# A change to a kernel

A Trainium2 kernel in raw Bass. Each change is traced through the code before it is run; then its result is given, and at the end why.

## The inputs

From the reference program:

~~~python
kernel_name = 'mk_decoder_preln_d1_seqx_r8_ae37d6'
~~~

The reference program's inputs, by name, type and shape:

~~~text
x: float32 [32, 64, 512]
ctx_4096: float32 [32, 64, 512]
L0_attn_qkv_w: float32 [12288, 512]
L0_attn_out_w: float32 [512, 4096]
L0_attn_gate_w: float32 [4096, 512]
L0_attn_norm_w: float32 [4096]
L0_xattn_Wq: float32 [64, 64]
L0_xattn_bq: float32 [64]
L0_xattn_Wk: float32 [64, 64]
L0_xattn_bk: float32 [64]
L0_xattn_Wv: float32 [64, 64]
L0_xattn_bv: float32 [64]
L0_ffn_identity: float32 [512, 512]
~~~

## The kernel

This version passes the check below. Parts that the changes do not touch are left out, as marked.

~~~python
from collections import namedtuple
from contextlib import ExitStack
import numpy as np
import concourse.bass as bass
from concourse import mybir
from concourse.alu_op_type import AluOpType as ALU
ACT = mybir.ActivationFunctionType
AX = mybir.AxisListType
F32 = mybir.dt.float32
F32R = mybir.dt.float32r
P = 128
B, SEQ, D = 32, 64, 512
TOKENS = B * SEQ
TILES = TOKENS // P
CH = D // P
# ... lines 16 to 35 left out
class Cross:
    def __init__(self, nc, sb, home, sem, bank, x1, ident, x, ctx_in, eye_in, consts):
        self.nc, self.bank, self.x1, self.ident = nc, bank, x1, ident
# ... lines 39 to 46 left out
        self.minus_max, self.row_sum, self.row_inv = (sb(n, [P, 2, CH, 2]) for n in ("minus_max", "row_sum", "row_inv"))
        self.stats, self.mv = sb("stats2", [P, 2, 6]), sb("mv2", [P, 2, 2])
        self.rstd, self.shift = sb("rstd2", [P, 2]), sb("shift", [P, 2])
        prob_0 = home("prob_0", [P, 2, CH, D])
        self.q_hi, self.q_lo, self.k_hi = (home(n, [P, 2, D], F32R) for n in ("q_hi", "q_lo", "k_hi"))
        prob_1 = home("prob_1", [P, 2, CH, D])
        self.prob = prob_0, prob_1
        self.k_lo = home("k_lo", [P, 2, D], F32R)
        self.v = home("v2", [P, 2, CH, P])
        home("room", [P, 2 * D])
        self.xr = home("xr", [P, TILES, D])
        self.eye = home("eye", [P, CH, D])
        self.homes = (2 * 2 * CH + 3 * 2 + 2 + 2 + 2 + TILES + CH) * D
        self.xn2, self.scale = self.spare[:, 0:D], self.spare[:, D:2 * D]
# ... lines 61 to 63 left out
        names = """consts_landed summed ms_ready rrms_ready x1_ready eye_landed
            qk_mm q_hi_ready k_hi_ready q_ready k_ready s_mm max_ready exp_ready inv_ready v_mm v_ready
            ln2_stats ln2_var ln2_eps ln2_root ln2_rstd xn2_ready
            ln3_stats ln3_var ln3_eps ln3_root ln3_rstd xn3_ready""".split()
        self.S = {n: sem("b_" + n) for n in names}
# ... lines 69 to 80 left out
    def inv_root(self, pool, n, i, t):
        S, rstd = self.S, self.rstd[:, i:i + 1]
        pool.wait_ge(S[f"ln{n}_var"], t + 1)
        self.nc.gpsimd.tensor_scalar(rstd, self.mv[:, i, 1:2], EPS, None, ALU.add).then_inc(S[f"ln{n}_eps"], 1)
# ... lines 85 to 89 left out
    def q_high(self, act, t, at):
        act.wait_ge(self.S["qk_mm"], t + 1)
        self.nc.scalar.activation(self.q_hi[:, t % 2], self.bank[:, at], ACT.Identity,
                                  bias=self.bias[:, 0:1]).then_inc(self.S["q_hi_ready"], 1)
    def k_high(self, act, t, at):
        act.wait_ge(self.S["qk_mm"], t + 1)
        self.nc.scalar.activation(self.k_hi[:, t % 2], self.bank[:, at], ACT.Identity,
                                  bias=self.bias[:, 1:2]).then_inc(self.S["k_hi_ready"], 1)
    def exps(self, act, t, j, i, at):
        act.wait_ge(self.S["max_ready"], t * CH + (j + 1))
        self.nc.scalar.activation(self.prob[t % 2][:, i, j], self.bank[:, at], ACT.Exp,
                                  bias=self.minus_max[:, t % 2, j, i:i + 1],
                                  accum_out=self.row_sum[:, t % 2, j, i:i + 1]).then_inc(self.S["exp_ready"], 1)
    def normed(self, act, n, i, t, dst):
        act.wait_ge(self.S[f"ln{n}_rstd"], t + 1)
        self.nc.scalar.activation(dst, self.x1[:, t], ACT.Identity, bias=self.shift[:, i:i + 1],
                                  scale=self.rstd[:, i:i + 1]).then_inc(self.S[f"xn{n}_ready"], 1)
    def mean_squares(self, dve, half, at):
        tiles = slice(half * HT, (half + 1) * HT)
        dve.wait_ge(self.S["summed"], half + 1)
        self.nc.vector.tensor_scalar(self.ms[:, tiles], self.bank[:, at, tiles], 1.0 / (HEADS * HD), EPS, ALU.mult,
                                     ALU.add).then_inc(self.S["ms_ready"], 1)
    def row_max(self, dve, t, j, pair):
        dve.wait_ge(self.S["s_mm"], t * CH + (j + 1))
# ... lines 114 to 121 left out
    def q_low(self, dve, t, at):
        dve.wait_ge(self.S["q_hi_ready"], t + 1)
        self.nc.vector.scalar_tensor_tensor(out=self.q_lo[:, t % 2], in0=self.bank[:, at], scalar=self.bias[:, 0:1],
                                            in1=self.q_hi[:, t % 2].bitcast(F32), op0=ALU.add, op1=ALU.subtract)\
            .then_inc(self.S["q_ready"], 1)
    def k_low(self, dve, t, at):
        dve.wait_ge(self.S["k_hi_ready"], t + 1)
        self.nc.vector.scalar_tensor_tensor(out=self.k_lo[:, t % 2], in0=self.bank[:, at], scalar=self.bias[:, 1:2],
                                            in1=self.k_hi[:, t % 2].bitcast(F32), op0=ALU.add, op1=ALU.subtract)\
            .then_inc(self.S["k_ready"], 1)
    def inverse(self, dve, t):
        dve.wait_ge(self.S["exp_ready"], 2 * CH * (t + 1))
        self.nc.vector.reciprocal(self.row_inv[:, t % 2], self.row_sum[:, t % 2]).then_inc(self.S["inv_ready"], 1)
    def make_x1(self, dve, t):
# ... lines 136 to 139 left out
        self.nc.vector.scalar_tensor_tensor(out=self.x1[:, t], in0=self.x1[:, t], scalar=self.rrms[:, t:t + 1],
                                            in1=self.xr[:, t], op0=ALU.mult, op1=ALU.add)\
            .then_inc(self.S["x1_ready"], 1)
        dve.wait_ge(self.S["x1_ready"], t + 1)
    def layernorm(self, dve, n, i, t):
        self.nc.vector.bn_stats(self.stats[:, i], self.x1[:, t]).then_inc(self.S[f"ln{n}_stats"], 1)
        dve.wait_ge(self.S[f"ln{n}_stats"], t + 1)
        self.nc.vector.bn_aggr(self.mv[:, i], self.stats[:, i]).then_inc(self.S[f"ln{n}_var"], 1)
    def keep_values(self, dve, t, at):
        dve.wait_ge(self.S["v_mm"], t + 1)
        self.nc.vector.tensor_copy(self.v[:, t % 2], self.bank[:, at].rearrange("p (c n) -> p c n", c=CH))\
            .then_inc(self.S["v_ready"], 1)
# ... lines 152 to 170 left out
    def values(self, pe, t, at):
        pe.wait_ge(self.S["xn2_ready"], t + 1)
        for c in range(CH):
            s = slice(c * P, (c + 1) * P)
            m = self.nc.tensor.matmul(self.bank[:, at, s], self.xn2[:, s], self.wv[:, :], start=True, stop=True)
        m.then_inc(self.S["v_mm"], 1)
def decoder_layer(nc, x, ctx_in, w_pairs, w_out, norm_w, decay, ident_in, wq_in, wk_in, wv_in, bq_in, bk_in,
                  bv_in, eye_in, out):
    with ExitStack() as both:
        def sb(stack, name, shape, dt=F32):
            return stack.enter_context(nc.sbuf_tensor(name, shape, dt))
        def sem(name):
            return both.enter_context(nc.semaphore(name))
        bank = both.enter_context(nc.psum_tensor("bank", [P, 8, 512], F32))
        attn_acc = sb(both, "attn_acc", [P, TILES, D])
        sq_acc = sb(both, "sq_acc", [P, TOKENS])
        ident = sb(both, "ident", [P, P])
        ones = sb(both, "ones", [P, 2])
        with ExitStack() as early:
            cross = Cross(nc, lambda name, shape, dt=F32: sb(both, name, shape, dt),
                          lambda name, shape, dt=F32: sb(early, name, shape, dt), sem, bank, attn_acc, ident, x, ctx_in,
                          eye_in, (wq_in, wk_in, wv_in, bq_in, bk_in, bv_in))
        first = attention(nc, sb, sem, bank, attn_acc, sq_acc, ident, ones, cross, x, w_pairs, w_out, norm_w, decay,
                          ident_in)
        second = cross_and_ffn(nc, sb, sem, bank, attn_acc, ident, cross, out)
# ... lines 196 to 216 left out
def attention(nc, sb, sem, bank, attn_acc, sq_acc, ident, ones, cross, x, w_pairs, w_out, norm_w, decay, ident_in):
    with ExitStack() as own:
# ... lines 219 to 254 left out
        VA, VB, QK0, QK1, G01, QK2, QK3, G23 = range(8)
        SILU = {VA: 0, VB: 1, QK0: 2, QK1: 3, QK2: 4, QK3: 5}
# ... lines 257 to 279 left out
        def at(d, n):
            return type(d) is int and d == n
        def count(half, d, per, more):
            return d * per + (half * QUADS * per + more)
        def normed(half, p):
            return [attn_acc[:, half * HT + p + TT * row, c * 2 * P:(c + 1) * 2 * P] for row in range(2) for c in range(2)]
# ... lines 286 to 289 left out
        def piece(half, p, r):
            b11, b21, b12, b22 = normed(half, p)
            t1, t2, t3, t4n = summed(p)
            return ((b11, b21), (b22, t1), (t2, t3), (t4n,))[r]
        def whole(*tiles):
            return tuple((p, r) for p in tiles for r in range(4))
        WITH_VALUES = whole(2)[:3], whole(2)[3:] + whole(3)[:2], whole(3)[2:]
# ... lines 297 to 307 left out
        def result(call, i, k):
            if call in (VA, VB):
                p = 0 if call == VA else 2
                return v[:, k, p:p + 2, i * 2 * P:(i + 1) * 2 * P]
            return gate[:, i, k] if call in (G01, G23) else qk[:, i, k]
        def shaped(call, ap):
            return ap.rearrange("p (t n) -> p t n", t=2) if call in (VA, VB) else ap
# ... lines 315 to 319 left out
        def before(half, d):
            return None if half == 0 and at(d, 0) else (half, d - 1) if not at(d, 0) else (half - 1, LAST)
        def after(half, d):
            return None if half == 1 and at(d, LAST) else (half, d + 1) if not at(d, LAST) else (half + 1, 0)
        def sync(sp):
            def load(raw, src, landed):
                sp.dma_start(raw[:, 0:4], src.rearrange("p (r n) -> p r n", r=4)).then_inc(landed, 16)
            sp.dma_start(ident[:, :], ident_in).then_inc(const_landed, 16)
# ... lines 328 to 338 left out
            def body(half, d):
# ... lines 340 to 342 left out
                if half == 0 and at(d, 0):
# ... lines 344 to 358 left out
                load(raw1, w_pairs[following[1], VA], raw1_landed)
# ... lines 360 to 387 left out
        def gpsimd(pool):
# ... lines 389 to 391 left out
            def inv_roots(cols, n, nth):
                pool.wait_ge(var_ready, n)
                nc.gpsimd.tensor_scalar(rstd[:, cols], mv[:, cols, 1], EPS, None, ALU.add).then_inc(eps_added, 1)
# ... lines 395 to 397 left out
            def token_sums(half, p):
                n = (half * TT + p) * 4
                b11, b21, b12, b22 = normed(half, p)
# ... lines 401 to 404 left out
                nc.gpsimd.tensor_tensor(t1, b12, b11, ALU.subtract).then_inc(t_made, 1)
                nc.gpsimd.tensor_tensor(t3, b22, b12, ALU.subtract).then_inc(t_made, 1)
                pool.wait_ge(t_made, n + 1)
                nc.gpsimd.tensor_tensor(t2, b22, t1, ALU.subtract).then_inc(t_made, 1)
                pool.wait_ge(t_made, n + 3)
                nc.gpsimd.tensor_tensor(t4n, b21, t2, ALU.subtract).then_inc(t_made, 1)
            def mix(raw, done, n):
                nc.gpsimd.tensor_tensor(raw[:, S1], raw[:, S3], raw[:, A22], ALU.add).then_inc(done, 1)
                pool.wait_ge(done, n + 1)
                nc.gpsimd.tensor_tensor(raw[:, S2], raw[:, S1], raw[:, A11], ALU.subtract).then_inc(done, 1)
                nc.gpsimd.tensor_tensor(raw[:, S3], raw[:, A11], raw[:, S3], ALU.subtract).then_inc(done, 1)
                pool.wait_ge(done, n + 2)
                nc.gpsimd.tensor_tensor(raw[:, S4], raw[:, A12], raw[:, S2], ALU.subtract).then_inc(done, 1)
# ... lines 418 to 427 left out
            def squares(half, d, s):
                for b in range(2):
                    pool.wait_ge(sq_made, count(half, d, 8, 4 * s + 2 * b + 2))
                    for h in range(HG):
                        acc = sq_acc[:, (half * 2 + b) * BT:(half * 2 + b + 1) * BT]
                        if at(d, 0) and s == 0 and h == 0:
                            nc.gpsimd.tensor_copy(acc, sq[:, b, h]).then_inc(sq_added, 1)
                        else:
                            pool.wait_ge(sq_added, count(half, d, 8, 4 * s + b * HG + h))
                            nc.gpsimd.tensor_tensor(acc, acc, sq[:, b, h], ALU.add).then_inc(sq_added, 1)
            def body(half, d):
                following = after(half, d)
                if half == 0 and at(d, 0):
                    mix0(half, d, 1)
                    last_block(half, d, VA)
                    mix1(half, d, 1, 2)
                else:
                    mix1(half, d, 1, 2)
                    last_block(half, d, VA)
# ... lines 447 to 451 left out
                if half == 0 and at(d, LAST):
# ... lines 453 to 459 left out
                if half == 0 and at(d, LAST):
# ... lines 461 to 464 left out
                if half == 0 and at(d, LAST):
# ... lines 466 to 469 left out
                if half == 0 and at(d, LAST):
# ... lines 471 to 473 left out
                if half == 0 and at(d, LAST):
# ... lines 475 to 493 left out
        def scalar(act):
            def cut(dst, raw, part, done):
                s = slice(0, 4) if part == 0 else slice(4, 7)
                nc.scalar.activation(dst[:, s], raw[:, s], ACT.Copy).then_inc(done, 1)
# ... lines 498 to 522 left out
            def cut_out(half, d, s):
                last = s == 1 and half == 1 and at(d, LAST)
# ... lines 525 to 527 left out
                for h in range(HG):
                    i = nc.scalar.activation(wo_hi[:, h], raw1[:, 2 * h:2 * h + 2].rearrange("p r n -> p (r n)"),
                                             ACT.Copy, scale=normw[:, bass.ds(d * 2 * HG + (s * HG + h), 1)])
                i.then_inc(hi_o, 1)
            def snapshot(half, d, call, dst, nth):
                act.wait_ge(p_mm, count(half, d, 56, 7 * call + (1, 3, 4)[nth]))
                nc.scalar.activation(dst, shaped(call, bank[:, (CHAIN, CHAIN, THIRD)[nth]]),
                                     ACT.Copy).then_inc(snapped, 1)
# ... lines 536 to 575 left out
            def square(half, d, s, b):
                if b == 0:
                    act.wait_ge(c22_ready, count(half, d, 6, (4, 6)[s]))
                if s or before(half, d):
                    act.wait_ge(sq_added, count(half, d, 8, 4 * s + 2 * b - 2))
                for top in range(2):
                    act.wait_ge(pv_mm, count(half, d, 8, 4 * s + 2 * b + top + 1))
                    nc.scalar.activation(by_tokens(sq[:, b], top), y_part(b, top), ACT.Square).then_inc(sq_made, 1)
            def y_high(half, d, s, b):
                if b == 1:
                    act.wait_ge(out_mm, count(half, d, 16, 8 * s + TT))
                for top in range(2):
                    act.wait_ge(y_made, count(half, d, 8, 4 * s + 2 * b + top + 1))
                    nc.scalar.activation(by_tokens(y_hi, top), y_part(b, top), ACT.Copy).then_inc(y_hi_ready, 1)
            def turned_hi(half, pieces):
                for p, r in pieces:
                    act.wait_ge(x_turned, (half * TT + p) * 4 + r + 1)
                    nc.scalar.activation(x_part(x_hi, r, p), turned_part(half, p, r), ACT.Copy).then_inc(x_hi_ready, 1)
            def weighted(half, d, s):
                square(half, d, s, 0)
                y_high(half, d, s, 0)
                square(half, d, s, 1)
            def body(half, d):
                previous, following = before(half, d), after(half, d)
                if at(d, 0):
                    project(half, d, VA, *(lambda i=i: turned_hi(half, WITH_VALUES[i]) for i in range(3)))
                    for part in range(2):
                        cut_qk0(half, d, part)
                else:
                    project(half, d, VA, lambda: cut_qk0(half, d, 0), lambda: cut_qk0(half, d, 1))
                project(half, d, VB)
                if previous:
                    y_high(*previous, 1, 1)
# ... lines 609 to 616 left out
                weighted(half, d, 0)
# ... lines 618 to 620 left out
                y_high(half, d, 0, 1)
                project(half, d, QK3)
                if following:
                    for part in range(2):
                        cut_va(*following, part)
                    for part in range(2):
                        cut_vb(*following, part)
# ... lines 628 to 636 stand in the diff
                    for j in range(CH):
                        for i in range(2):
# ... lines 639 to 648 stand in the diff
            nc.scalar.activation(sigmoid_set[:, :], ones[:, 0:1], ACT.Sigmoid)
            for part in range(2):
                cut_va(0, 0, part)
            for part in range(2):
                cut_vb(0, 0, part)
            turned_hi(0, whole(0, 1))
            act.wait_ge(normw_landed, 16)
# ... lines 656 to 660 left out
        def vector(dve):
            def cut(lo, hi, raw, part, done):
                s = slice(0, 4) if part == 0 else slice(4, 7)
                nc.vector.tensor_tensor(lo[:, s], raw[:, s], hi[:, s].bitcast(F32), ALU.subtract).then_inc(done, 1)
# ... lines 665 to 673 left out
            def cut_out(half, d, s):
                dve.wait_ge(hi_o, count(half, d, 2, s + 1))
                for h in range(HG):
                    i = nc.vector.scalar_tensor_tensor(
                        out=wo_lo[:, h], in0=raw1[:, 2 * h:2 * h + 2].rearrange("p r n -> p (r n)"),
                        scalar=normw[:, bass.ds(d * 2 * HG + (s * HG + h), 1)], in1=wo_hi[:, h].bitcast(F32),
                        op0=ALU.mult, op1=ALU.subtract)
                i.then_inc(w_o, 1)
            def add_snapshot(half, d, call, dst, src, nth):
                dve.wait_ge(p_mm, count(half, d, 56, 7 * call + (2, 5, 6)[nth]))
                dve.wait_ge(snapped, count(half, d, 24, 3 * call + (1, 3, 2)[nth]))
                nc.vector.tensor_tensor(dst, shaped(call, bank[:, (SECOND, CHAIN, THIRD)[nth]]), src,
                                        ALU.add).then_inc(c_added, 1)
# ... lines 687 to 713 left out
            def gated(half, d, s, b):
                dve.wait_ge(c_sig, count(half, d, 32, 4 * (G01, G23)[s] + 4))
                for top in range(2):
                    dve.wait_ge(sq_made, count(half, d, 8, 4 * s + 2 * b + top + 1))
                    y = y_part(b, top)
                    nc.vector.tensor_tensor(y, y, by_tokens(gate[:, :, b], top), ALU.mult).then_inc(y_made, 1)
            def y_low(half, d, s, b):
                for top in range(2):
                    dve.wait_ge(y_hi_ready, count(half, d, 8, 4 * s + 2 * b + top + 1))
                    nc.vector.tensor_tensor(by_tokens(y_lo, top), y_part(b, top), by_tokens(y_hi, top).bitcast(F32),
                                            ALU.subtract).then_inc(y_ready, 1)
            def weighted(half, d, s):
                gated(half, d, s, 0)
                y_low(half, d, s, 0)
                gated(half, d, s, 1)
            def add_out(half, d, s, i):
                dve.wait_ge(out_mm, count(half, d, 16, 8 * s + i + 1))
                acc = attn_acc[:, half * HT + i]
                if at(d, 0) and s == 0:
                    nc.vector.tensor_copy(acc, bank[:, out_bank(i)]).then_inc(out_added, 1)
                else:
                    nc.vector.tensor_tensor(acc, acc, bank[:, out_bank(i)], ALU.add)\
                        .then_inc(out_added, 1)
# ... lines 737 to 744 left out
            def normalise(half, p):
                dve.wait_ge(rstd_ready, p + 1 if half == 0 else TT + 1)
                for t in (p, p + TT):
                    nc.vector.tensor_scalar(attn_acc[:, half * HT + t], attn_acc[:, half * HT + t],
                                            mv[:, t, 0:1], rstd[:, t:t + 1], ALU.subtract,
                                            ALU.mult).then_inc(xn_ready, 1)
            def turned_lo(half, pieces):
                for p, r in pieces:
                    dve.wait_ge(x_hi_ready, (half * TT + p) * 4 + r + 1)
                    nc.vector.tensor_tensor(x_part(x_lo, r, p), turned_part(half, p, r),
                                            x_part(x_hi, r, p).bitcast(F32), ALU.subtract).then_inc(x_ready, 1)
            def body(half, d):
                previous, following = before(half, d), after(half, d)
                turning = half == 1 and at(d, 0)
                before_turning = half == 0 and at(d, LAST)
                if at(d, 0):
                    project(half, d, VA, lambda: turned_lo(half, WITH_VALUES[0] + WITH_VALUES[1]),
                            lambda: turned_lo(half, WITH_VALUES[2]))
                    for part in range(2):
                        cut_c(half, d, 0, part)
                else:
                    project(half, d, VA, lambda: cut_c(half, d, 0, 0))
                    cut_c(half, d, 0, 1)
                if previous:
                    for i in ((2,) if turning else (0, 1)):
                        add_out(*previous, 1, i)
# ... lines 771 to 774 left out
                if previous:
                    for i in ((3,) if turning else (2, 3)):
                        add_out(*previous, 1, i)
                    y_low(*previous, 1, 1)
# ... lines 779 to 782 left out
                for i in range(2):
                    if previous:
                        add_out(*previous, 1, TT + i)
# ... lines 786 to 790 left out
                for i in range(2):
                    cut_c(half, d, 1, i)
                    if previous:
                        add_out(*previous, 1, TT + 2 + i)
# ... lines 795 to 800 left out
                weighted(half, d, 0)
# ... lines 802 to 806 left out
                add_out(half, d, 0, 0)
                cut_a(half, d, 2, 1)
                add_out(half, d, 0, 1)
                decay_scores(half, d, 1, 0)
                for i in range(2):
                    cut_c(half, d, 2, i)
                    add_out(half, d, 0, 2 + i)
                y_low(half, d, 0, 1)
                project(half, d, QK3)
                for i in range(TT):
                    if following:
                        (cut_a, cut_b)[i // 2](*following, 0, i % 2)
                    add_out(half, d, 0, TT + i)
                if not following:
                    cross.make_x1(dve, 0)
                    cross.layernorm(dve, 2, 0, 0)
                decay_scores(half, d, 1, 1)
                if before_turning:
                    normalise(1, 2)
# ... lines 826 to 840 stand in the diff
                    for i in range(2, TT):
                        add_out(half, d, 1, i)
                    y_low(half, d, 1, 1)
# ... lines 844 to 849 stand in the diff
                    for i in range(TT + 2, HT):
# ... lines 851 to 860 stand in the diff
            normalise(0, 0)
            for part in range(2):
                cut_a(0, 0, 0, part)
            normalise(0, 1)
            statistics(0, (2, 2 + TT), 4)
            for part in range(2):
                cut_b(0, 0, 0, part)
            turned_lo(0, whole(0, 1))
# ... lines 869 to 876 left out
        def tensor(pe):
# ... lines 878 to 886 left out
            def project(half, d, call, w):
                for n, (a, b, to, part) in enumerate(PRODUCTS):
# ... lines 889 to 891 left out
                        nc.tensor.matmul(bank[:, to], w_hi[w][:, a, s], x_hi[:, b, c],
                                         start=part in ("first", "only") and c == 0, stop=False,
                                         skip_group_check=True)
                        nc.tensor.matmul(bank[:, to], w_hi[w][:, a, s], x_lo[:, b, c], start=False, stop=False,
                                         skip_group_check=True)
                        i = nc.tensor.matmul(bank[:, to], w_lo[w][:, a, s], x_hi[:, b, c], start=False,
                                             stop=part in ("last", "only") and c == 1, skip_group_check=True)
# ... lines 899 to 906 stand in the diff
                        s = slice(p * P, (p + 1) * P)
                        dst = bank[:, to, j * 2 * P:(j + 1) * 2 * P]
                        for c in range(2):
                            nc.tensor.matmul(dst, x_hi[:, b, c, s], v_hi[c][:, a],
                                             start=part in ("first", "only") and c == 0 and j == 0, stop=False,
                                             skip_group_check=True)
                            nc.tensor.matmul(dst, x_hi[:, b, c, s], v_lo[c][:, a], start=False, stop=False,
# ... lines 914 to 947 left out
            def turn(half, pieces):
                for p, r in pieces:
                    n = half * TT + p
                    if r == 0:
                        pe.wait_ge(xn_ready, 2 * n + 2)
                    else:
                        pe.wait_ge(t_made, 4 * n + (1, 3, 4)[r - 1])
                    order = 4 * (p - 2) + r
                    if half == 1 and p >= 2 and order >= 3:
                        pe.wait_ge(x_ready, 4 * n + r - 2)
                    elif half == 1 and p >= 2 and order < 2:
                        pe.wait_ge(out_added, count(0, LAST, 16, 9 + order))
                    elif p:
                        pe.wait_ge(x_ready, 4 * n - 3 + (r if half == 0 or p < 2 else 3))
                    for j, block in enumerate(piece(half, p, r)):
                        for c in range(2):
                            to = (2 * j + c) * P
                            k = nc.tensor.transpose(bank[:, turn_bank(half, p, r), to:to + P],
                                                    block[:, c * P:(c + 1) * P], ident[:, :])
                    k.then_inc(x_turned, 1)
# ... lines 968 to 983 left out
            def values(half, d):
                previous = before(half, d)
                turning = half == 1 and at(d, 0)
                if at(d, 0):
                    pe.wait_ge(x_ready, 16 * half + 8)
                else:
                    pe.wait_ge(c_added, count(half, d, 24, 0))
                    pe.wait_ge(c_sig, count(half, d, 32, 0))
                pe.wait_ge(w_a, count(half, d, 6, 2))
                pe.wait_ge(w_b, count(half, d, 4, 2))
                project_v(half, d, VA)
                if at(d, 0):
                    pe.wait_ge(x_ready, 16 * half + 16)
                if previous:
                    rest_out(*previous, 1, (2,) if turning else (0, 1))
                pe.wait_ge(silu_ready, count(half, d, 18, 3))
                project_v(half, d, VB)
                if previous:
                    rest_out(*previous, 1, (3,) if turning else (2, 3))
            def rest(half, d):
# ... lines 1004 to 1046 left out
                if half == 0 and at(d, LAST):
                    pe.wait_ge(c_added, count(half, d, 24, 24))
                    pe.wait_ge(c_sig, count(half, d, 32, 32))
                    turn(1, whole(0))
                    rest_out(half, d, 1, (0,))
                    turn(1, whole(1))
                    rest_out(half, d, 1, (1,))
                if not following:
                    pe.wait_ge(cross.S["consts_landed"], 16 * 6)
# ... lines 1056 to 1062 stand in the diff
                    pe.wait_ge(cross.S["exp_ready"], 2)
                    cross.scores(pe, 0, 2, early_pair[0])
                    rest_out(half, d, 1, (4, 5))
                    pe.wait_ge(cross.S["exp_ready"], 4)
                    cross.scores(pe, 0, 3, early_pair[1])
                    rest_out(half, d, 1, (6, 7))
# ... lines 1069 to 1075 stand in the diff
            turn(0, whole(0, 1))
            for half in range(2):
                values(half, 0)
                rest(half, 0)
                values(half, 1)
                with nc.Fori(1, LAST, engines=[pe.engine], hint_back_edge=True) as d:
                    rest(half, d)
                    values(half, d + 1)
                rest(half, LAST)
        return Programs(sync, gpsimd, scalar, vector, tensor)
def cross_and_ffn(nc, sb, sem, bank, x1, ident, cross, out):
    with ExitStack() as own:
        sb(own, "homes", [P, cross.homes])
        probT = sb(own, "probT", [P, CH, 2, D])
        xn3 = sb(own, "xn3", [P, D])
        xn3_hi = sb(own, "xn3_hi", [P, CH, P], F32R)
        xn3_lo = sb(own, "xn3_lo", [P, CH, P], F32R)
        eye_hi = sb(own, "eye_hi", [P, CH, D], F32R)
        eye_lo = sb(own, "eye_lo", [P, CH, D], F32R)
        prob, v, eye, scale, xn2, row_inv = cross.prob, cross.v, cross.eye, cross.scale, cross.xn2, cross.row_inv
        names = """eye_hi_cut eye_cut turned probT_a_ready probT_b_ready scale_mm scale_ready pv_mm scaled x2_ready
            xn3_turned xn3_hi_ready xn3_lo_ready ffn_mm out_ready stored""".split()
        S = {n: sem("c_" + n) for n in names} | cross.S
        out_t = out.rearrange("b s d -> (b s) d").rearrange("(t p) d -> t p d", p=P)
# ... lines 1100 to 1105 stand in the diff
                    sp.wait_ge(S["qk_mm"], t + 1)
                    cross.load_ctx(sp, t + 2)
                if t >= 2:
                    sp.wait_ge(S["out_ready"], t - 1)
                    sp.dma_start(out_t[t - 2], x1[:, t - 2]).then_inc(S["stored"], 16)
            for t in range(PAIRS - 2, PAIRS):
                sp.wait_ge(S["out_ready"], t + 1)
                sp.dma_start(out_t[t], x1[:, t]).then_inc(S["stored"], 16)
            sp.wait_ge(S["stored"], 16 * PAIRS)
        def gpsimd(pool):
            cross.inverse_rms(pool, 1)
            for t in range(PAIRS):
                if t:
                    cross.inv_root(pool, 3, 1, t - 1)
                if t + 2 < PAIRS:
                    cross.inv_root(pool, 2, 0, t + 2)
            cross.inv_root(pool, 3, 1, PAIRS - 1)
        def scalar(act):
            def keep_turned(t, c):
                act.wait_ge(S["turned"], t * CH + (c + 1))
                nc.scalar.activation(probT[:, c, 0], bank[:, PT], ACT.Copy).then_inc(S["probT_a_ready"], 1)
            def keep_scale(t):
                act.wait_ge(S["scale_mm"], t + 1)
                nc.scalar.activation(scale[:, :], bank[:, MISC], ACT.Copy).then_inc(S["scale_ready"], 1)
            def xn3_high(t):
                act.wait_ge(S["xn3_turned"], t + 1)
                nc.scalar.activation(xn3_hi[:, :, :], bank[:, MISC].rearrange("p (c n) -> p c n", c=CH),
                                     ACT.Copy).then_inc(S["xn3_hi_ready"], 1)
# ... lines 1134 to 1139 stand in the diff
                    cross.k_high(act, t + 2, KEYS)
                    cross.q_high(act, t + 2, MISC)
# ... lines 1142 to 1150 stand in the diff
                if t + 1 < PAIRS:
                    cross.exps(act, t + 1, 0, 1, 1)
                    cross.exps(act, t + 1, 1, 0, 2)
                keep_turned(t, 2)
                if t + 1 < PAIRS:
                    cross.exps(act, t + 1, 1, 1, 3)
# ... lines 1157 to 1165 stand in the diff
                if t + 1 < PAIRS:
                    cross.exps(act, t + 1, 3, 0, 2)
                    cross.exps(act, t + 1, 3, 1, 3)
                if t + 2 < PAIRS:
# ... lines 1170 to 1176 stand in the diff
                nc.vector.tensor_copy(probT[:, c, 1], bank[:, PT + 1]).then_inc(S["probT_b_ready"], 1)
            def add_cross(t):
                dve.wait_ge(S["pv_mm"], t + 1)
                dve.wait_ge(S["scale_ready"], t + 1)
                nc.vector.tensor_tensor(scale[:, :], bank[:, OUT], scale[:, :], ALU.mult)\
                    .then_inc(S["scaled"], 1)
                dve.wait_ge(S["scaled"], t + 1)
                nc.vector.scalar_tensor_tensor(out=x1[:, t], in0=scale[:, :], scalar=cross.bias[:, 2:3],
                                               in1=x1[:, t], op0=ALU.add, op1=ALU.add)\
                    .then_inc(S["x2_ready"], 1)
                dve.wait_ge(S["x2_ready"], t + 1)
            def xn3_low(t):
                dve.wait_ge(S["xn3_hi_ready"], t + 1)
                nc.vector.tensor_tensor(xn3_lo[:, :, :], bank[:, MISC].rearrange("p (c n) -> p c n", c=CH),
                                        xn3_hi[:, :, :].bitcast(F32), ALU.subtract)\
                    .then_inc(S["xn3_lo_ready"], 1)
            def add_ffn(t):
                dve.wait_ge(S["ffn_mm"], t + 1)
                nc.vector.tensor_tensor(x1[:, t], x1[:, t], bank[:, MISC], ALU.add).then_inc(S["out_ready"], 1)
            def eye_low(c):
# ... lines 1197 to 1202 stand in the diff
                    cross.k_low(dve, t + 2, KEYS)
                    cross.q_low(dve, t + 2, MISC)
                keep_turned(t, 1)
                if t + 1 < PAIRS:
                    cross.row_max(dve, t + 1, 0, FIRST)
                    cross.row_max(dve, t + 1, 1, SECOND)
                if t + 2 < PAIRS:
                    cross.make_x1(dve, t + 2)
                    dve.wait_ge(S["xn2_ready"], t + 2)
                    cross.layernorm(dve, 2, 0, t + 2)
                keep_turned(t, 2)
                if t == 1:
                    for c in range(2, CH):
                        eye_low(c)
                if t + 1 < PAIRS:
                    cross.keep_values(dve, t + 1, MISC)
                    cross.row_max(dve, t + 1, 2, FIRST)
# ... lines 1220 to 1228 stand in the diff
                    dve.wait_ge(S["xn3_ready"], t)
                add_cross(t)
                cross.layernorm(dve, 3, 1, t)
                if t + 1 < PAIRS:
# ... lines 1233 to 1240 stand in the diff
                    pe.wait_ge(S["exp_ready"], 2 * CH * (t + 1))
                if t or c:
                    pe.wait_ge(S["probT_a_ready"], t * CH + c)
                    pe.wait_ge(S["probT_b_ready"], t * CH + c)
                for i in range(2):
                    for j in range(CH):
                        m = nc.tensor.transpose(bank[:, PT + i, j * P:(j + 1) * P],
                                                prob[t % 2][:, i, j, c * P:(c + 1) * P], ident[:, :])
                m.then_inc(S["turned"], 1)
            def weigh(t, c):
                if c == 0:
                    pe.wait_ge(S["v_ready"], t + 1)
                    if t:
                        pe.wait_ge(S["scaled"], t)
                pe.wait_ge(S["probT_a_ready"], t * CH + (c + 1))
                pe.wait_ge(S["probT_b_ready"], t * CH + (c + 1))
                for i in range(2):
                    s = slice(i * SEQ, (i + 1) * SEQ)
                    m = nc.tensor.matmul(bank[s, OUT], v[:, t % 2, c, s], probT[:, c, i], start=(c == 0),
                                         stop=(c == CH - 1))
                if c == CH - 1:
                    m.then_inc(S["pv_mm"], 1)
            def spread_scale(t):
                pe.wait_ge(S["inv_ready"], t + 1)
                for j in range(CH):
                    for i in range(2):
                        m = nc.tensor.matmul(bank[i * SEQ:(i + 1) * SEQ, MISC, j * P:(j + 1) * P],
                                             row_inv[:, t % 2, j, i:i + 1].broadcast_to([P, SEQ]),
                                             ident[:, :], start=True, stop=True)
                m.then_inc(S["scale_mm"], 1)
            def turn_xn3(t):
                pe.wait_ge(S["xn3_ready"], t + 1)
                for c in range(CH):
                    s = slice(c * P, (c + 1) * P)
                    m = nc.tensor.transpose(bank[:, MISC, s], xn3[:, s], ident[:, :])
                m.then_inc(S["xn3_turned"], 1)
            def ffn(t):
                if t == 0:
                    pe.wait_ge(S["eye_cut"], CH)
                pe.wait_ge(S["xn3_lo_ready"], t + 1)
                for c in range(CH):
                    nc.tensor.matmul(bank[:, MISC], xn3_hi[:, c], eye_hi[:, c], start=(c == 0), stop=False)
                    nc.tensor.matmul(bank[:, MISC], xn3_hi[:, c], eye_lo[:, c], start=False, stop=False)
                    m = nc.tensor.matmul(bank[:, MISC], xn3_lo[:, c], eye_hi[:, c], start=False,
                                         stop=(c == CH - 1))
                m.then_inc(S["ffn_mm"], 1)
            for t in range(PAIRS):
                turn(t, 0)
                if t + 2 < PAIRS:
                    if t >= 2:
                        pe.wait_ge(S["out_ready"], t - 1)
# ... lines 1292 to 1294 left out
                    cross.project_qk(pe, t + 2, MISC, KEYS)
                turn(t, 1)
                if t + 1 < PAIRS:
                    cross.scores(pe, t + 1, 0, FIRST)
                    if t + 2 < PAIRS:
                        pe.wait_ge(S["k_ready"], t + 3)
                    cross.scores(pe, t + 1, 1, SECOND)
                if t + 2 < PAIRS:
                    pe.wait_ge(S["q_ready"], t + 3)
                elif t >= 2:
                    pe.wait_ge(S["out_ready"], t - 1)
# ... lines 1306 to 1308 left out
                turn(t, 2)
                if t + 1 < PAIRS:
                    pe.wait_ge(S["scale_ready"], t + 1)
                    cross.values(pe, t + 1, MISC)
                    pe.wait_ge(S["exp_ready"], 2 * CH * (t + 1) + 2)
                    cross.scores(pe, t + 1, 2, FIRST)
                    pe.wait_ge(S["exp_ready"], 2 * CH * (t + 1) + 4)
                    cross.scores(pe, t + 1, 3, SECOND)
                else:
                    pe.wait_ge(S["scale_ready"], t + 1)
                if t:
                    if t + 1 < PAIRS:
                        pe.wait_ge(S["v_ready"], t + 2)
                    turn_xn3(t - 1)
                turn(t, 3)
                weigh(t, 2)
                weigh(t, 3)
# ... lines 1326 to 1333 stand in the diff
    import concourse.bacc as bacc
    from concourse.bass_utils import run_bass_kernel_spmd
    def blocks(w):
        return np.stack([w[:, :, 0, 0], w[:, :, 0, 1], w[:, :, 1, 1], w[:, :, 1, 0]], axis=2).reshape(QUADS, P, 8 * P)
    def pairs(w):
        w = w.reshape(QUADS, 2, HD, 2, 2, P).transpose(0, 5, 1, 3, 4, 2).reshape(QUADS, P, 2, 2, 2 * P)
        return blocks(w)
    def values(w):
        w = w.reshape(QUADS, 2, 2 * HD, 2, 2, P).transpose(4, 0, 5, 1, 3, 2)
        return [blocks(w[c]) for c in range(2)]
# ... lines 1344 to 1346 left out
    projections = [*values(qkv[:, :, 2]), *qk[:2], pairs(gates[:, 0]), *qk[2:], pairs(gates[:, 1])]
# ... lines 1348 to 1358 left out
        both = np.zeros((P, P), np.float32)
# ... lines 1360 to 1362 left out
    arrays |= {
        "wq_in": diagonal(L0_xattn_Wq), "wk_in": diagonal(L0_xattn_Wk), "wv_in": diagonal(L0_xattn_Wv),
        "bq_in": column(L0_xattn_bq), "bk_in": column(L0_xattn_bk), "bv_in": column(L0_xattn_bv),
        "eye_in": np.ascontiguousarray(np.asarray(L0_ffn_identity).T.reshape(CH, P, D).transpose(1, 0, 2)),
# ... lines 1367 to 1374 left out
~~~

## The check

Each version is built for the chip and then run in the instruction-level simulator with its race detector on. The run must end, and the outputs must be finite and agree with the reference within bounds. A version can fail by a data race, a semaphore race, a deadlock, NaN or inf, wrong values, a read of memory that it has not written, or a refusal by the build. The simulator fills memory that was never written with NaN and refuses most reads of bytes that still belong to an earlier tile. The race detector takes semaphore waits and drains, with what follows from them, as order. Queue order serves between TensorE's matmuls and transposes, except in the row-tile case below; on another engine it does not order a compute instruction's write after an earlier compute instruction's read, whatever the distance. It also counts as data races, when nothing orders them, two engines on one PSUM bank and 32-partition quadrant, reads included; two matmuls from different row tiles of one tiling mode into one bank and quadrant; and two Pool instructions in which different Q7 cores both read or both write the same 16 partitions, the cores being counted from each operand's start partition. A wait on an engine's compute instruction covers its earlier compute instructions. Most reads of SBUF or PSUM bytes last written under another tensor's name are refused, padding included.

## Change 1, to the kernel above

~~~diff
--- before.py
+++ after.py
@@ -628,9 +628,11 @@
                 project_gate(half, d, G23, lambda: cut_out(half, d, 1))
                 if not following:
                     cross.normed(act, 2, 0, 0, cross.xn2)
-                weighted(half, d, 1)
+                square(half, d, 1, 0)
+                y_high(half, d, 1, 0)
                 if half == 0 and at(d, LAST):
                     turned_hi(1, whole(0, 1))
+                square(half, d, 1, 1)
                 if not following:
                     cross.k_high(act, 0, 7)
                     cross.q_high(act, 0, 4)
@@ -639,10 +641,10 @@
                             cross.exps(act, 0, j, i, range(8)[early_pair[j % 2]][i])
                         if j == 0:
                             y_high(half, d, 1, 1)
+                    act.wait_ge(cross.S["v_mm"], 1)
+                    cross.normed(act, 2, 0, 1, cross.xn2)
                     cross.k_high(act, 1, 3)
                     cross.q_high(act, 1, 2)
-                    act.wait_ge(cross.S["v_mm"], 1)
-                    cross.normed(act, 2, 0, 1, cross.xn2)
             for raw, call, landed in ((raw1, VA, raw1_landed), (raw0, VB, raw0_landed)):
                 act.dma_start(raw[:, 0:4], w_pairs[0, call].rearrange("p (r n) -> p r n", r=4)).then_inc(landed, 16)
             act.wait_ge(consts_set, 2)
@@ -826,15 +828,17 @@
                 project_gate(half, d, G23, lambda: cut_out(half, d, 1))
                 if before_turning:
                     normalise(1, 3)
-                weighted(half, d, 1)
+                gated(half, d, 1, 0)
+                y_low(half, d, 1, 0)
                 if before_turning:
-                    turned_lo(1, whole(0))
-                    add_out(half, d, 1, 0)
-                    turned_lo(1, whole(1))
-                    add_out(half, d, 1, 1)
+                    turned_lo(1, whole(0, 1))
+                    for i in range(2):
+                        add_out(half, d, 1, i)
+                gated(half, d, 1, 1)
                 if not following:
                     cross.k_low(dve, 0, 7)
                     cross.q_low(dve, 0, 4)
+                    cross.keep_values(dve, 0, 2)
                     for i in range(2):
                         add_out(half, d, 1, i)
                     cross.row_max(dve, 0, 0, early_pair[0])
@@ -844,6 +848,8 @@
                     cross.row_max(dve, 0, 1, early_pair[1])
                     cross.row_max(dve, 0, 2, early_pair[0])
                     cross.make_x1(dve, 1)
+                    dve.wait_ge(cross.S["xn2_ready"], 1)
+                    cross.layernorm(dve, 2, 0, 1)
                     for i in range(TT, TT + 2):
                         add_out(half, d, 1, i)
                     cross.row_max(dve, 0, 3, early_pair[1])
@@ -851,10 +857,7 @@
                         add_out(half, d, 1, i)
                     cross.k_low(dve, 1, 3)
                     cross.q_low(dve, 1, 2)
-                    dve.wait_ge(cross.S["xn2_ready"], 1)
-                    cross.layernorm(dve, 2, 0, 1)
                     cross.inverse(dve, 0)
-                    cross.keep_values(dve, 0, 1)
                     cross.mean_squares(dve, 1, 0)
             statistics(0, (0, TT), 0)
             statistics(0, (1, 1 + TT), 2)
@@ -899,8 +902,8 @@
                     i.then_inc(p_mm, 1)
             def project_v(half, d, call):
                 for n, (a, b, to, part) in enumerate(PRODUCTS):
-                    if call == VA and at(d, 0) and n in (2, 4, 6):
-                        turn(half, WITH_VALUES[n // 2 - 1])
+                    if call == VA and at(d, 0) and n in ((1, 3, 5) if half else (2, 4, 6)):
+                        turn(half, WITH_VALUES[(n - 1) // 2])
                     ready_for(half, d, call, n)
                     for j in range(2):
                         p = (0, 2)[call] + j
@@ -1056,7 +1059,9 @@
                     pe.wait_ge(c_added, count(half, d, 24, 24))
                     pe.wait_ge(c_sig, count(half, d, 32, 32))
                     cross.project_qk(pe, 0, 4, 7)
+                    cross.values(pe, 0, 2)
                     rest_out(half, d, 1, (0, 1))
+                    pe.wait_ge(cross.S["v_ready"], 1)
                     cross.scores(pe, 0, 0, early_pair[0])
                     rest_out(half, d, 1, (2, 3))
                     cross.scores(pe, 0, 1, early_pair[1])
@@ -1069,7 +1074,6 @@
                     pe.wait_ge(cross.S["exp_ready"], 6)
                     cross.project_qk(pe, 1, 2, 3)
                     pe.wait_ge(out_added, count(half, d, 16, 14))
-                    cross.values(pe, 0, 1)
                     sums(1, 0)
                     pe.wait_ge(out_added, 2 * QUADS * 16)
             pe.wait_ge(const_landed, 16)
@@ -1100,6 +1104,8 @@
         PAIRS = TILES
         KEYS, PT, OUT, MISC = 3, 4, 6, 7
         FIRST, SECOND = slice(0, 2), slice(2, 4)
+        def last_turned(n):
+            return bank[:, (MISC, 0)[n], 0:2 * P].rearrange("p (c n) -> p c n", c=2)
         def sync(sp):
             for t in range(PAIRS):
                 if t + 2 < PAIRS:
@@ -1134,6 +1140,8 @@
             def eye_high(c):
                 act.wait_ge(S["eye_landed"], 16)
                 nc.scalar.activation(eye_hi[:, c], eye[:, c], ACT.Copy).then_inc(S["eye_hi_cut"], 1)
+            for c in range(CH):
+                eye_high(c)
             for t in range(PAIRS):
                 keep_turned(t, 0)
                 if t + 2 < PAIRS:
@@ -1142,9 +1150,6 @@
                 keep_turned(t, 1)
                 if t:
                     cross.normed(act, 3, 1, t - 1, xn3[:, :])
-                else:
-                    for c in range(0, 2):
-                        eye_high(c)
                 if t + 1 < PAIRS:
                     cross.exps(act, t + 1, 0, 0, 0)
                 keep_scale(t)
@@ -1157,9 +1162,6 @@
                     cross.exps(act, t + 1, 2, 0, 0)
                 if t:
                     xn3_high(t - 1)
-                else:
-                    for c in range(2, CH):
-                        eye_high(c)
                 keep_turned(t, 3)
                 if t + 1 < PAIRS:
                     cross.exps(act, t + 1, 2, 1, 1)
@@ -1170,7 +1172,9 @@
                     act.wait_ge(S["v_mm"], t + 2)
                     cross.normed(act, 2, 0, t + 2, xn2)
             cross.normed(act, 3, 1, PAIRS - 1, xn3[:, :])
-            xn3_high(PAIRS - 1)
+            for n in range(2):
+                act.wait_ge(S["xn3_turned"], PAIRS + n)
+                nc.scalar.activation(xn3_hi[:, 2 * n:2 * n + 2], last_turned(n), ACT.Copy).then_inc(S["xn3_hi_ready"], 1)
         def vector(dve):
             def keep_turned(t, c):
                 dve.wait_ge(S["turned"], t * CH + (c + 1))
@@ -1197,6 +1201,8 @@
                 dve.wait_ge(S["eye_hi_cut"], c + 1)
                 nc.vector.tensor_tensor(eye_lo[:, c], eye[:, c], eye_hi[:, c].bitcast(F32),
                                         ALU.subtract).then_inc(S["eye_cut"], 1)
+            for c in range(0, 2):
+                eye_low(c)
             for t in range(PAIRS):
                 keep_turned(t, 0)
                 if t + 2 < PAIRS:
@@ -1220,9 +1226,6 @@
                 keep_turned(t, 3)
                 if t:
                     xn3_low(t - 1)
-                else:
-                    for c in range(0, 2):
-                        eye_low(c)
                 if t + 1 < PAIRS:
                     cross.row_max(dve, t + 1, 3, SECOND)
                 if t:
@@ -1233,8 +1236,14 @@
                     cross.inverse(dve, t + 1)
                 if t:
                     add_ffn(t - 1)
-            xn3_low(PAIRS - 1)
-            add_ffn(PAIRS - 1)
+            for n in range(2):
+                dve.wait_ge(S["xn3_hi_ready"], PAIRS + n)
+                nc.vector.tensor_tensor(xn3_lo[:, 2 * n:2 * n + 2], last_turned(n),
+                                        xn3_hi[:, 2 * n:2 * n + 2].bitcast(F32),
+                                        ALU.subtract).then_inc(S["xn3_lo_ready"], 1)
+            dve.wait_ge(S["ffn_mm"], PAIRS)
+            nc.vector.tensor_tensor(x1[:, PAIRS - 1], x1[:, PAIRS - 1], bank[:, OUT],
+                                    ALU.add).then_inc(S["out_ready"], 1)
         def tensor(pe):
             def turn(t, c):
                 if c == 0:
@@ -1326,8 +1335,19 @@
                 if t:
                     ffn(t - 1)
             pe.wait_ge(S["out_ready"], PAIRS - 1)
-            turn_xn3(PAIRS - 1)
-            ffn(PAIRS - 1)
+            pe.wait_ge(S["xn3_ready"], PAIRS)
+            for n in range(2):
+                for c in range(2):
+                    m = nc.tensor.transpose(last_turned(n)[:, c], xn3[:, (2 * n + c) * P:(2 * n + c + 1) * P],
+                                            ident[:, :])
+                m.then_inc(S["xn3_turned"], 1)
+            for c in range(CH):
+                if c % 2 == 0:
+                    pe.wait_ge(S["xn3_lo_ready"], PAIRS + c // 2)
+                nc.tensor.matmul(bank[:, OUT], xn3_hi[:, c], eye_hi[:, c], start=(c == 0), stop=False)
+                nc.tensor.matmul(bank[:, OUT], xn3_hi[:, c], eye_lo[:, c], start=False, stop=False)
+                m = nc.tensor.matmul(bank[:, OUT], xn3_lo[:, c], eye_hi[:, c], start=False, stop=(c == CH - 1))
+            m.then_inc(S["ffn_mm"], 1)
         return Programs(sync, gpsimd, scalar, vector, tensor)
 def kernel(x, ctx_4096, L0_attn_qkv_w, L0_attn_out_w, L0_attn_gate_w, L0_attn_norm_w, L0_xattn_Wq, L0_xattn_bq,
            L0_xattn_Wk, L0_xattn_bk, L0_xattn_Wv, L0_xattn_bv, L0_ffn_identity):
~~~

### Trace

1. Hunks in order.
 - ACT tail: `weighted(half, d, 1)` is unrolled, and `turned_hi(1, whole(0, 1))` moves ahead of `square(half, d, 1, 1)`.
 - ACT tail: `normed(act, 2, 0, 1, xn2)` and its `v_mm` wait move ahead of `k_high(1)` and `q_high(1)`.
 - DVE: the matching reorder, with `turned_lo` and `add_out` 0, 1 before `gated(1,1)`. `keep_values(0, 2)` and `layernorm(2,0,1)` come earlier.
 - PE `project_v`: for half 1 the turns go before products 1, 3, 5.
 - PE: `values(pe, 0, 2)` is early, followed by a `v_ready` wait.
 - Second phase: `eye_high` and two `eye_low` are hoisted. The last tile's turn and ffn are split over MISC, bank 0 and OUT.

2. First reorder, half 0, LAST. Does ACT wait on `x_turned` while PE needs `square(1,1)`? In the old order `square(1,1)`, which waits for `pv_mm`, came before `turned_hi`, so PE had to issue those pv matmuls without needing the turned halves back. PE then issues `turn(1, whole(0))`, `rest_out (0,)`, `turn(1, whole(1))`. By name, `rest_out` 0 uses y of b=0, which `y_low(1,0)` supplies before `turned_lo`. Turn p=1, r=0 has n=5 and waits `x_ready` 17, the first piece of p=0. It does not wait on `add_out`, so moving `add_out` 0 after both `turned_lo` groups forms no visible cycle.

3. Pool could still form one: turn r≥1 waits `t_made`, and Pool's `squares` waits on `sq_made` of b=1, which now comes after `turned_hi`. A cycle needs Pool to run `squares(0, LAST, 1)` before `token_sums(1, 0)` or `token_sums(1, 1)`. Pool's body lines are left out. `normalise(1,2)` and `normalise(1,3)` stand before the s=1 weighting, so the sums of p=0, 1 can precede it. Nothing printed shows the bad order.

4. Does any later waiter lose cover because `x_ready` 24 and `out_added` 9, 10 now precede `gated(1,1)`? The y banks of b=1 are still read by `y_low(*previous, 1, 1)` in the next body. A turn at half 1, d 0 that used them would already have been wrong, so those banks are not the turn's.

5. `project_v`. Index for half 0: n=2, 4, 6 gives (n-1)//2 = 0, 1, 2. For half 1: n=1, 3, 5 gives 0, 1, 2. Each group is turned once.
 Group 0 (orders 0, 1, 2) waits `out_added` 9, 10 and `x_ready` 24, all met without VA products. Group 1 (orders 3, 4, 5) waits `x_ready` 25, 26, 27 with p_mm at 3 issued. DVE's first lambda must follow at most its p_mm 2 add, since old group 1 at p_mm 4 already preceded the p_mm 5 add. ACT's first lambda must need no snapshot at p_mm 4; its snapshots are at 1, 3, 4 and the lambda order is left out. Group 2 waits 28, 29 with p_mm 5, and ACT's snapshots need at most 4. No cycle is visible.

6. `values(pe, 0, 2)`. It reads xn2 after `xn2_ready` 1, set by `normed(act, 2, 0, 0)` before `square(1,0)`. The constants wait precedes it. Is bank 2 free? Before it PE waits `c_added` 24 and `c_sig` 32, which release the projection banks. Turns run under the same two waits at half 0, and `project_qk(0, 4, 7)` takes only two banks. The constants CHAIN, SECOND and THIRD are left out, so bank 2 being one of them is consistent but not printed. The next writer is closed: `pe.wait_ge(cross.S["v_ready"], 1)` precedes `scores(pe, 0, 0, early_pair[0])`, so DVE has read bank 2 first.

7. `keep_values(0, 2)` writes v slot 0. The homes alias attention's own buffers, whose list is left out. The write waits `v_mm` 1, which covers all PE work up to `project_qk(0)`: projections, scores and pv. Buffers that `rest_out` or Pool still read would collide. k_lo, directly below v, is already written by `k_low(0)` at this same point, so the neighbourhood is dead there. The end of that dead region is not printed.
 Cycle check: DVE reaches it after `q_low(0)`, and for `rest_out` (0, 1) PE needs only what DVE raises earlier, y_ready among it. No cycle.

8. `layernorm(2,0,1)`: `dve.wait_ge(cross.S["xn2_ready"], 1)` means ACT has used shift and rstd of tile 0 before stats and mv slot 0 are rewritten. ACT's `normed(1)` waits `ln2_rstd` 2 and `v_mm` 1, the latter protecting xn2 from `values(0)`. ACT is past all eight exps there, and DVE's `row_max` 3 does not wait for `normed(1)`. `k_high(1)` then waits `qk_mm` 2, whose matmuls use ctx (the sync loop reloads ctx after `qk_mm`). No loop.

9. Hoisted `eye_high`: eye_hi lies after homes (96 KiB), probT and the xn3 buffers, over attention space. Has everybody finished there? ACT has just waited `qk_mm` 2, which follows `rest_out (6, 7)`, so PE is done with y and wo. Pool's squares remain; `normed(1)` waited `ln2_rstd` 2, and if Pool makes that after its last squares the wait covers them. That order is left out. DVE's hoisted `eye_low` follows `mean_squares(1, 0)`, which waits `summed` 2, the end of PE's sums; eye_low 0, 1 then 2, 3 keeps `eye_cut` reaching 4.

10. Last tile. The loop leaves `xn3_turned`, `xn3_hi_ready` and `xn3_lo_ready` at 15 each (tiles 0 to 14). The tail brings them to 16 and 17, and waits are `PAIRS + n` = 16, 17 and `PAIRS + c // 2` = 16, 16, 17, 17. `ffn_mm` reaches 16 and `out_ready` 16, which sync awaits.
 MISC is free by `out_ready` 15. Bank 0's last exps and row_max precede `xn3_ready` 16 and `out_ready` 15. OUT was read by `add_cross(15)`, which precedes the layernorm behind `xn3_ready` 16. xn3_hi is rewritten after `xn3_turned` 16, issued after `ffn(14)`. ACT and DVE read MISC in turn, and PE then writes only bank 0 and OUT. All views are 256 columns, `[P, 2, P]`, matching on both sides.

11. After `sums(1, 0)`, bank 0 is next written by `scores(1, 0, FIRST)` after `probT_b_ready` 1, which DVE raises after `mean_squares`. That closes it.

12. The printed lines show no certain fault. The riskiest access is `values(pe, 0, 2)` with the v write behind it, closed on the reading side by the `v_ready` wait and on the writing side by the `c_added` and `c_sig` waits, as far as printed. The forecast is a pass, with a data race over bank 2 or an aliased home as the leading alternative.

Verdict before the run: it passes the check (chance of passing: 71 in 100).

### Result

The version passed the check. It also gave the right result on a Trainium2 chip.

## Why change 1 passed

A near version failed with a data race:

~~~text
PsumBankConflict: PSUM bank conflict (core 0): DVE READ(bank) and the earlier Activation READ(bank) both use PSUM bank 7, partitions 0-31, and nothing orders them: the earlier instruction is Activation instruction #1802 and engine DVE is only synchronized with Activation instructions through #1799.
Prior Instruction I-3857 : ACT Activation out=[dt.float32r@xn3_hi_set+384:[[512, 128], [1, 128]]] in=[dt.float32@bank_set+3968:[[4096, 128], [1, 128]], 0, 1, 0] func=ActivationFunctionType.Copy  update:S[c_xn3_hi_ready]++1
[cut]
~~~

From that version to this one:

~~~diff
--- before.py
+++ after.py
@@ -1105,4 +1105,6 @@
         KEYS, PT, OUT, MISC = 3, 4, 6, 7
         FIRST, SECOND = slice(0, 2), slice(2, 4)
+        def last_turned(n):
+            return bank[:, (MISC, 0)[n], 0:2 * P].rearrange("p (c n) -> p c n", c=2)
         def sync(sp):
             for t in range(PAIRS):
@@ -1171,8 +1173,7 @@
                     cross.normed(act, 2, 0, t + 2, xn2)
             cross.normed(act, 3, 1, PAIRS - 1, xn3[:, :])
-            act.wait_ge(S["xn3_turned"], PAIRS)
-            for c in range(CH):
-                nc.scalar.activation(xn3_hi[:, c], bank[:, MISC, c * P:(c + 1) * P],
-                                     ACT.Copy).then_inc(S["xn3_hi_ready"], 1)
+            for n in range(2):
+                act.wait_ge(S["xn3_turned"], PAIRS + n)
+                nc.scalar.activation(xn3_hi[:, 2 * n:2 * n + 2], last_turned(n), ACT.Copy).then_inc(S["xn3_hi_ready"], 1)
         def vector(dve):
             def keep_turned(t, c):
@@ -1236,7 +1237,8 @@
                 if t:
                     add_ffn(t - 1)
-            for c in range(CH):
-                dve.wait_ge(S["xn3_hi_ready"], PAIRS + c)
-                nc.vector.tensor_tensor(xn3_lo[:, c], bank[:, MISC, c * P:(c + 1) * P], xn3_hi[:, c].bitcast(F32),
+            for n in range(2):
+                dve.wait_ge(S["xn3_hi_ready"], PAIRS + n)
+                nc.vector.tensor_tensor(xn3_lo[:, 2 * n:2 * n + 2], last_turned(n),
+                                        xn3_hi[:, 2 * n:2 * n + 2].bitcast(F32),
                                         ALU.subtract).then_inc(S["xn3_lo_ready"], 1)
             dve.wait_ge(S["ffn_mm"], PAIRS)
@@ -1334,7 +1336,13 @@
                     ffn(t - 1)
             pe.wait_ge(S["out_ready"], PAIRS - 1)
-            turn_xn3(PAIRS - 1)
+            pe.wait_ge(S["xn3_ready"], PAIRS)
+            for n in range(2):
+                for c in range(2):
+                    m = nc.tensor.transpose(last_turned(n)[:, c], xn3[:, (2 * n + c) * P:(2 * n + c + 1) * P],
+                                            ident[:, :])
+                m.then_inc(S["xn3_turned"], 1)
             for c in range(CH):
-                pe.wait_ge(S["xn3_lo_ready"], PAIRS + c)
+                if c % 2 == 0:
+                    pe.wait_ge(S["xn3_lo_ready"], PAIRS + c // 2)
                 nc.tensor.matmul(bank[:, OUT], xn3_hi[:, c], eye_hi[:, c], start=(c == 0), stop=False)
                 nc.tensor.matmul(bank[:, OUT], xn3_hi[:, c], eye_lo[:, c], start=False, stop=False)
~~~

The easiest place to break is the last tile's pipelined cut of `xn3`, where ACT makes the high part of one piece while DVE subtracts another. The line that keeps it right is `return bank[:, (MISC, 0)[n], 0:2 * P]...`: half 0 lies in bank 7, half 1 in bank 0. DVE's n=0 read waits for `xn3_hi_ready` 16, so ACT has finished with bank 7. ACT's n=1 read, which may still be running, touches bank 0, and DVE follows it there only at 17.

The near version kept all four chunks in `bank[:, MISC, c * P:(c + 1) * P]`. Its message names ACT #1802 reading `bank_set+3968`; 3968 = 7*512 + 384, which is chunk 3. DVE is synchronized only through #1799, likely chunk 0, so its wait `PAIRS + c` at c = 0 left ACT's later reads of the same bank unordered. Different columns do not help.

The rule comes from the message: two reads by two engines conflict in one bank and partition quadrant. The Trainium skill's PSUM page agrees, with ScalarE-read against VectorE-read measured as raising the collision error on trn2. The near version on a chip: not run.

The trace in hindsight. The forecast was right. Step 10 decides it: the waits 16 and 17 and the banks MISC, 0 and OUT recount correctly.

One ordering in it is false: "PE then writes only bank 0 and OUT". PE issues the n=1 transposes straight after n=0, with no wait on ACT or DVE, so the bank 0 write may overlap their reads of MISC; the separate bank makes it safe. Its list 16, 16, 17, 17 also names two waits too many: `if c % 2 == 0` leaves PE only the waits 16 and 17. The step also does not spell out that ACT's n=1 read may overlap DVE's n=0 read.

Steps 3, 5, 6, 7 and 9 rested partly on left-out lines: Pool's order, the lambda order, the bank constants and turn banks, and the aliased homes. The pass settles those doubts for the simulator, and the chip run gave the right result.

To carry over. When a PSUM tile's evacuation is split into pieces so that ACT and DVE work on different pieces at once, check that the pieces in flight lie in different banks (or quadrants); a per-piece semaphore over disjoint columns of one bank does not order the engines, even for reads.
